# A change to a kernel

A Trainium2 kernel in raw Bass. Each change is traced through the code before it is run; then its result is given, and at the end why.

## The inputs

The reference program's inputs, by name, type and shape:

~~~text
L0_attn_x: float32 [4, 2048, 512]
L0_attn_norm_w: float32 [512]
L0_attn_in_proj_w: float32 [2320, 512]
L0_attn_conv_w: float32 [1280, 4]
L0_attn_conv_b: float32 [1280]
L0_attn_dt_bias: float32 [16]
L0_attn_A_log: float32 [16]
L0_attn_D: float32 [16]
L0_attn_gnorm_w: float32 [1024]
L0_attn_out_proj_w: float32 [512, 1024]
L0_ffn_w_router: float32 [512, 64]
L0_ffn_b_router: float32 [64]
L0_ffn_we_gate: float32 [64, 512, 256]
L0_ffn_we_up: float32 [64, 512, 256]
L0_ffn_we_down: float32 [64, 256, 512]
L0_ffn_ws_gate: float32 [512, 256]
L0_ffn_ws_up: float32 [512, 256]
L0_ffn_ws_down: float32 [256, 512]
L0_c: float32 [4, 512]
L0_wmod: float32 [512, 3072]
~~~

## The kernel

This version passes the check below. Parts that the changes do not touch are left out, as marked.

~~~python
import concourse.bass as bass
from concourse import mybir
from contextlib import ExitStack
FP32 = mybir.dt.float32
FP32R = mybir.dt.float32r
BF16 = mybir.dt.bfloat16
I32 = mybir.dt.int32
U32 = mybir.dt.uint32
ALU = mybir.AluOpType
ACT = mybir.ActivationFunctionType
AX = mybir.AxisListType
P = 128
BATCH, SEQ, DM = 4, 2048, 512
# ... lines 14 to 16 left out
KD = DM // P
DI = 1024
KI = DI // P
NH, HD = 16, 64
NE = 10
TAPS = 4
DIN = 2 * DI + 2 * P + NH
EXPERTS, TOPK, FF = 64, 8, 256
# ... lines 25 to 35 left out
ROW = DM + EXPERTS
KEY = 1 << 20
# ... lines 38 to 41 left out
NACC = 2
def wait_apart(eng, sem, value, passed):
    eng.wait_ge(sem, value)
    eng.sem_inc(passed, 1)
def at_least(eng, sem, value):
    if isinstance(value, int) and value <= 0:
        return
    eng.wait_ge(sem, value)
class Order:
    def __init__(self, eng, sem, per):
        self.eng, self.sem, self.per = eng, sem, per
    def begin(self, chunk):
        self.base, self.n = chunk * self.per, 0
    def mark(self, ins):
        ins.then_inc(self.sem, 1)
        self.n += 1
        return self.n
    def wait(self, n=None):
        self.eng.wait_ge(self.sem, self.base + (self.n if n is None else n))
    def wait_apart(self, passed):
        wait_apart(self.eng, self.sem, self.base + self.n, passed)
    def end(self):
        assert self.n == self.per, (self.n, self.per)
def program(nc, x, c_t, w_mod, w_in, conv_w, conv_b, dt_bias, a_log, d_skip, norm_w, gnorm_w,
# ... lines 66 to 73 left out
    with ExitStack() as top:
        sems = {}
        def sem(name):
            sems[name] = nc.alloc_semaphore(name=name)
            return sems[name]
        def tile(stack, name, shape, dt=FP32):
            return stack.enter_context(nc.sbuf_tensor(name, shape, dt))
        bank = [top.enter_context(nc.psum_tensor(f"bank{i}", [P, 1024], FP32)) for i in range(4)]
        def half(i):
            return bank[i // 2][:, (i % 2) * 512:(i % 2) * 512 + 512]
        ident = tile(top, "ident", [P, P])
        tri = tile(top, "tri", [P, P])
# ... lines 86 to 89 left out
        nbase = tile(top, "nbase", [P, EXPERTS])
        mixer(nc, top, sem, tile, bank, half, locals())
        passed = sems.pop("passed")
# ... lines 93 to 96 left out
        sems["passed"] = passed
        route_tables = tables(nc, top, sem, tile, bank, half, locals())
        ff = feed_forward(nc, top, tile)
        experts(nc, top, sem, tile, bank, half, locals(), route_tables, ff)
        combine(nc, top, sem, tile, bank, half, locals(), ff)
def mixer(nc, top, sem, tile, bank, half, env):
# ... lines 103 to 109 left out
    ident, tri, tri_strict, ones, iota_e, iota_p, nbase = (env[k] for k in (
        "ident", "tri", "tri_strict", "ones", "iota_e", "iota_p", "nbase"))
    with ExitStack() as ph:
        def sb(name, shape, dt=FP32):
            return tile(ph, name, shape, dt)
        mod = sb("mod", [P, 2, 5, DM])
        w_in = sb("w_in", [P, KD, DIN])
        w_out = sb("w_out", [P, KI, DM])
        conv_w = sb("conv_w", [P, NE, TAPS])
        conv_b = sb("conv_b", [P, NE])
        dt_bias = sb("dt_bias", [P, NH])
        a_neg = sb("a_neg", [P, NH])
        d_skip = sb("d_skip", [P, NH])
        norm_w = sb("norm_w", [P, KD])
        gnorm_w = sb("gnorm_w", [P, KI])
        w_router = sb("w_router", [P, KD, EXPERTS])
# ... lines 126 to 132 stand in the diff
        tri_bf = sb("tri_bf", [P, P], BF16)
        ones_bf = sb("ones_bf", [P, P], BF16)
        s_zero = sem("s_zero")
# ... lines 136 to 138 left out
        s_const = sem("s_const")
# ... lines 140 to 144 left out
        with ExitStack() as st:
# ... lines 146 to 161 left out
            with nc.Block() as block:
                @block.sync
                def _(sp):
# ... lines 165 to 172 left out
                    sp.dma_start(list_dram.rearrange("(p m j) a -> p m (j a)", p=P, m=LREP),
                                 pad_id[:].unsqueeze(1).to_broadcast([P, LREP, P])).then_inc(s_list, 16)
# ... lines 175 to 183 left out
                def _(pool):
                    nc.gpsimd.memset(ident[:], 0.0).then_inc(s_const, 1)
                    nc.gpsimd.memset(tri[:], 1.0).then_inc(s_const, 1)
                    nc.gpsimd.memset(tri_strict[:], 1.0).then_inc(s_const, 1)
                    nc.gpsimd.memset(ones[:], 1.0).then_inc(s_const, 1)
                    nc.gpsimd.memset(starts[:], 1.0).then_inc(s_const, 1)
                    nc.gpsimd.memset(ends[:], 1.0).then_inc(s_const, 1)
# ... lines 191 to 197 stand in the diff
                                            base=0, pattern=[[-1, P]], channel_multiplier=1).then_inc(s_const, 1)
                    nc.gpsimd.affine_select(out=tri[:], in_=tri[:], compare_op=ALU.is_ge, fill=0.0,
                                            base=0, pattern=[[1, P]], channel_multiplier=-1).then_inc(s_const, 1)
                    nc.gpsimd.affine_select(out=tri_strict[:], in_=tri_strict[:], compare_op=ALU.is_gt, fill=0.0,
                                            base=0, pattern=[[1, P]], channel_multiplier=-1).then_inc(s_const, 1)
                    nc.gpsimd.memset(starts[:].rearrange("p (b c) -> p b c", b=BATCH)[:, :, 0:1], 0.0).then_inc(s_const, 1)
                    nc.gpsimd.memset(ends[:].rearrange("p (b c) -> p b c", b=BATCH)[:, :, CPB - 1:CPB], 0.0).then_inc(s_const, 1)
# ... lines 205 to 218 left out
                    pool.wait_ge(s_const, 16)
                    nc.gpsimd.tensor_copy(tri_bf[:], tri_strict[:]).then_inc(s_const, 1)
                @block.scalar
                def _(act):
                    act.wait_ge(s_const, 8)
                    act.dma_start(h2_dram[TOKENS:TOKENS + P, :], zeros[:]).then_inc(s_zero, 16)
                    for dram in acc_dram:
                        act.dma_start(dram.rearrange("(p n) d -> p n d", p=P),
                                      zeros[:, 0:DM].unsqueeze(1).to_broadcast([P, TOKENS // P + 1, DM])).then_inc(s_zero, 16)
# ... lines 228 to 233 left out
                    for k in range(KD):
                        nc.scalar.activation(w_in[:, k, 0:DIN // 2], w_in[:, k, 0:DIN // 2], ACT.Copy,
                                             scale=norm_w[:, k:k + 1]).then_inc(s_act_set, 1)
                    for k in range(KI):
                        nc.scalar.activation(w_out[:, k, :], w_out[:, k, :], ACT.Copy,
                                             scale=gnorm_w[:, k:k + 1]).then_inc(s_act_set, 1)
# ... lines 240 to 250 left out
                def _(dve):
# ... lines 252 to 285 left out
                            dve.wait_ge(s_mod, n + 5)
                            nc.vector.tensor_tensor(row, mod_abs[:], mod_sign[:], ALU.mult).then_inc(s_mod, 1)
                            n += 6
# ... lines 289 to 294 stand in the diff
        st1 = sb("st1", [P, 6])
        mv1 = sb("mv1", [P, 2])
        ve1 = sb("ve1", [P, 1])
# ... lines 298 to 301 left out
        junk = sb("junk", [P, DI], mybir.dt.bfloat16)
        ssq = sb("ssq", [P, 1])
        rre = sb("rre", [P, 1])
# ... lines 305 to 314 stand in the diff
        sp_r = sb("sp_r", [P, NH])
        sp_s = sb("sp_s", [P, NH])
        sp_q = sb("sp_q", [P, NH])
        sp_p = sb("sp_p", [P, NH])
        sp_m = sb("sp_m", [P, NH])
        dt = sb("dt", [P, NH])
# ... lines 321 to 327 stand in the diff
        x1s = sb("x1s", [P, DI])
        x2s = sb("x2s", [P, DI])
        lm = sb("lm", [P, NH * P])
        tmp_s = sb("tmp_s", [P, DI])
        y = sb("y", [P, DI])
# ... lines 333 to 335 left out
        y_t = sb("y_t", [P, KI, P])
# ... lines 337 to 358 left out
        picked = sb("picked", [P, EXPERTS], BF16)
# ... lines 360 to 362 left out
        key = sb("key", [P, EXPERTS])
        kmax = sb("kmax", [P, 8])
        w_raw = sb("w_raw", [P, PARTS, WP])
        w_hi = sb("w_hi_m", [P, PARTS, WP], FP32R)
        pos = sb("pos", [P, 2, TOPK], I32)
        x_in = [sem("x_in0"), sem("x_in1")]
        x1_st = [sem("x1_st0"), sem("x1_st1")]
        h2_st = [sem("h2_st0"), sem("h2_st1")]
        list_st = [sem("list_st0"), sem("list_st1")]
        w_ld = [sem(f"w_ld{i}") for i in range(PARTS)]
# ... lines 373 to 379 stand in the diff
                 "hn2_done h2_half h2_done h2T_ps h2T_sb rt_ps rt_th sc_done picked_done rank_ps rank_done pos_done "
                 "dve_sp ln1_var ln1_rs ln2_var ln2_rs rr_var r2_var dve_e dve_f dve_b dve_t1 dve_t2 dve_l wd_done w_hi w_lo").split()
        S = {n: sem(n) for n in names}
# ... lines 383 to 387 left out
        def col(t, chunk):
            if isinstance(chunk, int):
                return t[:, chunk:chunk + 1]
            return t[:, bass.ds(chunk, 1)]
        def rows_of(dram, chunk):
# ... lines 393 to 398 stand in the diff
            return t.unsqueeze(2).to_broadcast([P, t.shape[1], w])
        def steps(eng, step, between={}):
            def one(s):
# ... lines 402 to 411 left out
        def split_hi(act, j, i):
            act.wait_ge(w_ld[i], 16 * (j + 1))
            nc.scalar.copy(w_hi[:, i, :], w_raw[:, i, :]).then_inc(S["w_hi"], 1)
        def split_lo(dve, j, i):
            dve.wait_ge(S["w_hi"], PARTS * j + i + 1)
            nc.vector.tensor_tensor(w_raw[:, i, :].bitcast(FP32R), w_raw[:, i, :],
                                    w_hi[:, i, :].bitcast(FP32), ALU.subtract).then_inc(S["w_lo"], 1)
# ... lines 419 to 426 left out
        with nc.Block() as block:
# ... lines 428 to 466 left out
            def _(pool):
# ... lines 468 to 529 left out
                for p in range(2):
                    pool.wait_ge(list_st[p], 16 * TOPK * NCH // 2)
            @block.scalar
            def _(act):
                def step(e, f, c, t, q, p, ws):
                    if ws is not None:
                        split_hi(act, ws, 0)
                    if c is not None:
                        act.wait_ge(S["dt_done"], c + 1)
# ... lines 539 to 544 left out
                        at_least(act, S["x1s_done"], c)
                        at_least(act, S["yadd_done"], c)
                        nc.scalar.copy(xt[:], bank[1][:]).then_inc(S["xt_sb"], 1)
                        act.wait_ge(S["small_sb"], c + 1)
                        at_least(act, S["yoff_sb"], c)
                        at_least(act, S["x2s_done"], c)
                        nc.scalar.activation(eacs[:], acs[:], ACT.Exp).then_inc(S["exps"], 1)
                        at_least(act, S["states_ps"], c)
# ... lines 553 to 599 stand in the diff
                        nc.scalar.activation(trt[:], half(4)[:, RT:RT + EXPERTS], ACT.Tanh, scale=0.5).then_inc(S["rt_th"], 1)
                    if e is not None:
# ... lines 602 to 604 left out
                    if f is not None:
                        act.wait_ge(S["dt_abs"], f + 1)
                        nc.scalar.activation(sp_u[:], sp_a[:], ACT.Exp, scale=-1.0).then_inc(S["dt_u"], 1)
# ... lines 608 to 635 stand in the diff
                def step(e, f, c, t, q, p, ws):
                    if c is not None:
                        pe.wait_ge(S["xbc_done"], c + 1)
                        at_least(pe, S["rank_done"], c - 1)
                        at_least(pe, S["yadd_done"], c)
                        for i in range(KI):
                            last = nc.tensor.transpose(bank[1][:, i * P:(i + 1) * P], xbc[:, p, i, :], ident[:])
                        last.then_inc(S["xtok_ps"], 1)
                        at_least(pe, S["yT_sb"], c)
                        pe.wait_ge(S["dt_done"], c + 1)
# ... lines 646 to 648 left out
                        nc.tensor.matmul(half(4)[:, 2 * P + NH:2 * P + 2 * NH], ones[:], dta[:], start=True, stop=True).then_inc(S["small_ps"], 1)
                        at_least(pe, S["x1_done"], c)
                        for j in range(2):
# ... lines 652 to 655 left out
                            for i in range(2):
                                at = j * DI + i * 512
                                last = nc.tensor.matmul(dst[:, i * 512:(i + 1) * 512], above[:], lm[:, at:at + 512], start=True, stop=True)
                            last.then_inc(S["rows_ps"], 1)
                    if f is not None:
                        pe.wait_ge(S["xr_done"], f + 1)
                        at_least(pe, S["gz_done"], 2 * f - 1)
                        for k in range(KD):
                            last = nc.tensor.transpose(half(0)[:, k * P:(k + 1) * P], xr[:, k * P:(k + 1) * P], ident[:])
# ... lines 665 to 681 stand in the diff
                        pe.wait_ge(S["h2_done"], t + 1)
                        pe.wait_ge(S["yT_sb"], t + 1)
                        for k in range(KD):
# ... lines 685 to 704 stand in the diff
                        pe.wait_ge(S["x2s_done"], c + 1)
                        for j in range(2):
# ... lines 707 to 725 stand in the diff
                        pe.wait_ge(S["y_done"], c + 1)
                        pe.wait_ge(S["state_done"], c + 1)
# ... lines 728 to 751 stand in the diff
                tt, ts, stt = nc.vector.tensor_tensor, nc.vector.tensor_scalar, nc.vector.scalar_tensor_tensor
                SERIES, SERIES_IN_ROUTE = 11, 9
                def softplus_series(f, n):
                    if f is None:
                        return
                    if n == 0:
                        dve.wait_ge(S["dt_u"], f + 1)
                        done = ts(sp_r[:], sp_u[:], 2.0, None, ALU.add)
                    else:
                        softplus.wait()
# ... lines 762 to 765 left out
                    elif n == 3:
                        done = tt(sp_q[:], sp_s[:], sp_s[:], ALU.mult)
                    elif n == 4:
                        done = ts(sp_p[:], sp_q[:], 1.0 / 15, 1.0 / 13, ALU.mult, ALU.add)
                    elif n == 5:
                        done = tt(sp_p[:], sp_p[:], sp_q[:], ALU.mult)
                    elif n > 5:
                        done = stt(out=sp_p[:], in0=sp_p[:], scalar=1.0 / (11, 9, 7, 5, 3)[n - 6], in1=sp_q[:],
# ... lines 774 to 779 stand in the diff
                        split_lo(dve, ws, 0)
# ... lines 781 to 787 stand in the diff
                        tt(acs[:, 2 * NH:3 * NH], acs[:, NH:2 * NH], acs[:, 0:NH], ALU.subtract).then_inc(S["small_sb"], 1)
                    if c is not None:
                        dve.wait_ge(S["xt_sb"], c + 1)
                        dve.wait_ge(S["dt_done"], c + 1)
                        at_least(dve, S["x2s_done"], c)
                        tt(heads(x1s[:]), heads(xt[:]), per_head(dt[:]), ALU.mult).then_inc(S["x1s_done"], 1)
# ... lines 794 to 808 stand in the diff
                        early.mark(nc.vector.bn_stats(st1[:], xin[:, p, :]))
                        at_least(dve, S["ln1_stat"], e)
                        early.wait_apart(passed)
                        early.mark(nc.vector.bn_aggr(mv1[:], st1[:]))
                        early.wait()
                        ts(ve1[:], mv1[:, 1:2], LN_EPS, None, ALU.add).then_inc(S["ln1_var"], 1)
                        early.end()
# ... lines 816 to 839 stand in the diff
                    if c is not None:
                        dve.wait_ge(S["yoff_ps"], c + 1)
                        at_least(dve, S["yT_ps"], c)
                        at_least(dve, S["ssq2_done"], c)
                        tt(heads(y[:]), heads(bank[3][:]), per_head(eacs[:, 0:NH]), ALU.mult).then_inc(S["yoff_sb"], 1)
                        dve.wait_ge(S["states_ps"], c + 1)
                        dve.wait_ge(S["tmps_done"], c + 1)
                        tt(state[:], tmp_s[:], bank[2][:], ALU.add).then_inc(S["state_done"], 1)
                    if c is not None:
                        dve.wait_ge(S["ydiag_ps"], c + 1)
                        dve.wait_ge(S["yoff_sb"], c + 1)
                        back.mark(tt(y[:], y[:], bank[1][:], ALU.add))
                        back.wait()
                        dve.wait_ge(S["xd_done"], c + 1)
# ... lines 854 to 860 stand in the diff
                        ts(sc[:], trt[:], 0.5, 0.5, ALU.mult, ALU.add).then_inc(S["sc_done"], 1)
                        dve.wait_ge(S["sc_done"], t + 1)
                        route.mark(tt(swb[:], sc[:], b_router[:], ALU.add))
                        series(0)
                        route.wait_apart(passed)
# ... lines 866 to 868 left out
                        route.wait()
                        route.mark(tt(gs[:], g8[:, :, 0], g8[:, :, 1], ALU.add))
                        series(1)
                        route.wait_apart(passed)
                        route.mark(nc.vector.max(out=gmax[:], in_=gs[:]))
                        series(2)
                        route.wait_apart(passed)
                        route.mark(nc.vector.max_index(out=gidx[:], in_max=gmax[:], in_values=gs[:]))
                        series(3)
                        route.wait()
                        route.mark(nc.vector.tensor_copy(gidf[:], gidx[:]))
                        series(4)
                        route.wait()
                        route.mark(tt(gcmp[:], iota_e[:, 0:GROUPS].unsqueeze(2).to_broadcast([P, GROUPS, TOPG]),
                                      gidf[:, 0:TOPG].unsqueeze(1).to_broadcast([P, GROUPS, TOPG]), ALU.is_equal))
                        route.wait()
                        route.mark(nc.vector.tensor_reduce(gmask[:], gcmp[:], AX.X, ALU.max))
                        series(5)
                        route.wait()
                        route.mark(tt(heads(ms[:], GROUPS, 8), heads(swb[:], GROUPS, 8), per_head(gmask[:], 8), ALU.mult))
                        route.wait_apart(passed)
# ... lines 890 to 898 left out
                        route.wait()
                        route.mark(nc.vector.tensor_reduce(wsum[:], wd[:], AX.X, ALU.add))
                        route.end()
                    if f is not None:
                        dve.wait_ge(S["conv_th"], f + 1)
                        stt(out=xbc[:, 1 - p, :, :].rearrange("p n t -> p (n t)"), in0=xbc[:, 1 - p, :, :].rearrange("p n t -> p (n t)"),
                            scalar=1.0, in1=acc[:].rearrange("p n t -> p (n t)"), op0=ALU.add, op1=ALU.mult).then_inc(S["xbc_done"], 1)
# ... lines 906 to 908 left out
                    if t is not None:
                        place.begin(t)
                        route.wait(13)
                        place.mark(ts(winv[:], wsum[:], 1e-20, None, ALU.add))
                        place.wait()
                        place.mark(nc.vector.reciprocal(winv[:], winv[:]))
                        place.wait()
                        at_least(dve, h2_st[1 - p], 16 * (t // 2))
                        ts(h2[:, 1 - p, DM:ROW], wd[:], winv[:], 0.5 * ROUTED_SCALE, ALU.mult, ALU.mult).then_inc(S["wd_done"], 1)
                    if f is not None:
                        softplus.wait()
                        softplus.end()
                        stt(out=sp_m[:], in0=sp_p[:], scalar=1.0, in1=sp_s[:], op0=ALU.add, op1=ALU.mult)
                        ts(sp_r[:], sp_x[:], 0.0, None, ALU.max).then_inc(S["dve_sp"], 1)
                        dve.wait_ge(S["dve_sp"], 2 * f + 1)
                        stt(out=dt[:], in0=sp_m[:], scalar=2.0, in1=sp_r[:], op0=ALU.mult, op1=ALU.add).then_inc(S["dve_sp"], 1)
                        dve.wait_ge(S["dve_sp"], 2 * f + 2)
                        at_least(dve, S["rows_ps"], 2 * f)
# ... lines 927 to 947 stand in the diff
                        dve.wait_ge(S["out_ps"], c + 1)
                        dve.wait_ge(S["xg_done"], c + 1)
# ... lines 950 to 952 left out
                        back.mark(stt(out=x1[:, p, :], in0=half(7), scalar=r2[:], in1=modrow(G_A, c), op0=ALU.mult, op1=ALU.mult))
                        back.wait()
                        tt(x1[:, p, :], x1[:, p, :], xg[:, p, :], ALU.add).then_inc(S["x1_done"], 1)
# ... lines 956 to 958 left out
                        back.wait_apart(passed)
                        back.mark(nc.vector.bn_aggr(mv2[:], st2[:]))
# ... lines 961 to 966 stand in the diff
    E = EXPERTS
    HB = NBLK // 2
# ... lines 969 to 971 left out
    with ExitStack() as st:
        def sb(name, shape, dt=FP32):
            return tile(st, name, shape, dt)
# ... lines 975 to 1001 left out
        with nc.Block() as block:
# ... lines 1003 to 1015 left out
            def _(dve):
                own = Order(dve, s_own, 0)
                own.begin(0)
                tt, ts = nc.vector.tensor_tensor, nc.vector.tensor_scalar
# ... lines 1020 to 1080 left out
        last = nc.tensor.matmul(acc, a, b, start=(i == 0), stop=(i == len(terms) - 1))
    return last
def feed_forward(nc, top, tile):
    def sb(name, shape, dt=FP32):
        return tile(top, name, shape, dt)
# ... lines 1086 to 1089 left out
WSLOTS = 3
def experts(nc, top, sem, tile, bank, half, env, tab, ff):
    ident, h2_dram, acc_dram = env["ident"], env["h2_dram"], env["acc_dram"]
    hi_dram, lo_dram = env["hi_dram"], env["lo_dram"]
    SLOTS, YSLOTS = 8, 4
    passed = env["sems"]["passed"]
# ... lines 1096 to 1099 left out
    with ExitStack() as st:
        def sb(name, shape, dt=FP32):
            return tile(st, name, shape, dt)
# ... lines 1103 to 1106 left out
        w_in = [sem(f"w_in{i}") for i in range(WSLOTS)]
# ... lines 1108 to 1110 left out
        S = {n: sem("e_" + n) for n in names}
# ... lines 1112 to 1128 left out
        with nc.Block() as block:
# ... lines 1130 to 1220 left out
            def _(act):
                def step(b, q):
# ... lines 1223 to 1238 left out
                    if valid(prev):
# ... lines 1240 to 1243 left out
                        nc.scalar.activation(y[:, r % YSLOTS, :], half(6 + r % 2), ACT.Copy,
                                             scale=xg_flat[:, bass.ds(e + (r * ROW + DM), 1)]).then_inc(S["y_sb"], 1)
# ... lines 1246 to 1274 left out
def combine(nc, top, sem, tile, bank, half, env, ff):
# ... lines 1276 to 1279 left out
    SLOTS = 4
    with ExitStack() as st:
        def sb(name, shape, dt=FP32):
            return tile(st, name, shape, dt)
# ... lines 1284 to 1286 left out
        acc = [sb(f"acc_c{i}", [P, SLOTS, DM]) for i in range(NACC)]
# ... lines 1288 to 1294 left out
        S = {n: sem("c_" + n) for n in names}
# ... lines 1296 to 1477 left out
~~~

## The check

Each version is built for the chip and then run in the instruction-level simulator with its race detector on. The run must end, and the outputs must be finite and agree with the reference within bounds. A version can fail by a data race, a semaphore race, a deadlock, NaN or inf, wrong values, a read of memory that it has not written, or a refusal by the build. The simulator fills memory that was never written with NaN and refuses most reads of bytes that still belong to an earlier tile. The race detector takes semaphore waits and drains, with what follows from them, as order. Queue order serves between TensorE's matmuls and transposes, except in the row-tile case below; on another engine it does not order a compute instruction's write after an earlier compute instruction's read, whatever the distance. It also counts as data races, when nothing orders them, two engines on one PSUM bank and 32-partition quadrant, reads included; two matmuls from different row tiles of one tiling mode into one bank and quadrant; and two Pool instructions in which different Q7 cores both read or both write the same 16 partitions, the cores being counted from each operand's start partition. A wait on an engine's compute instruction covers its earlier compute instructions. Most reads of SBUF or PSUM bytes last written under another tensor's name are refused, padding included.

## Change 1, to the kernel above

~~~diff
--- before.py
+++ after.py
@@ -126,7 +126,7 @@
         b_router = sb("b_router", [P, EXPERTS])
         starts = sb("starts", [P, NCH])
         ends = sb("ends", [P, NCH])
-        raw = sb("raw", [P, 2, NE, TAPS - 1 + P])
+        xn_t = sb("xn_t", [P, KD, TAPS - 1 + P])
         state = sb("state", [P, DI])
         tok_id = sb("tok_id", [P, 2], I32)
         zeros = sb("zeros", [P, ROW])
@@ -191,7 +191,7 @@
                     nc.gpsimd.memset(state[:], 0.0).then_inc(s_const, 1)
                     nc.gpsimd.memset(zeros[:], 0.0).then_inc(s_const, 1)
                     nc.gpsimd.memset(ones_bf[:], 1.0).then_inc(s_const, 1)
-                    nc.gpsimd.memset(raw[:], 0.0).then_inc(s_const, 1)
+                    nc.gpsimd.memset(xn_t[:], 0.0).then_inc(s_const, 1)
                     nc.gpsimd.memset(minus_half[:], -0.5).then_inc(s_const, 1)
                     pool.wait_ge(s_const, 11)
                     nc.gpsimd.affine_select(out=ident[:], in_=ident[:], compare_op=ALU.not_equal, fill=1.0,
@@ -289,6 +289,8 @@
                     dve.wait_ge(s_mod, n)
                     nc.vector.tensor_copy(mod_abs[:, 0:1], mod_row[:, 0, 0:1]).then_inc(s_setup, 1)
         RT = 3 * P
+        XGROUPS = 4
+        OLD = TAPS - 1
         passed = sem("passed")
         SH_A, SC_A, G_A, SH_B, SC_B = range(5)
         xin = sb("xin", [P, 2, DM])
@@ -305,10 +307,9 @@
         rr = sb("rr", [P, 1])
         xr = sb("xr", [P, DM])
         xg = sb("xg", [P, 2, DM])
-        xn_t = sb("xn_t", [P, KD, P])
         acc = sb("acc", [P, NE, P])
         xbc = sb("xbc", [P, 2, NE, P])
-        gz = sb("gz", [P, DI])
+        gz = sb("gz", [P, 2, DI])
         sp_x = sb("sp_x", [P, NH])
         sp_a = sb("sp_a", [P, NH])
         sp_u = sb("sp_u", [P, NH])
@@ -321,7 +322,6 @@
         dta = sb("dta", [P, NH])
         xt = sb("xt", [P, DI])
         btok = sb("btok", [P, P])
-        gm = sb("gm", [P, P])
         acs = sb("acs", [P, 3 * NH])
         eacs = sb("eacs", [P, 3 * NH])
         etk = sb("etk", [P, NH])
@@ -373,7 +373,7 @@
         w_st = [sem(f"w_st{i}") for i in range(PARTS)]
         s_mod2 = sem("s_mod2")
         names = ("ln1_stat hn_done h_half h_done ssq_done rr_done xr_done xg_half xg_done "
-                 "xnT_ps xnT_sb xbc_ps raw_sb carry tap0 conv_done conv_th xbc_done dt_raw dt_abs dt_u dt_done "
+                 "xnT_ps xnT_sb xbc_ps carry tap0 taps conv_th xbc_done dt_raw dt_abs dt_u dt_done "
                  "z_ps z_th gz_done xtok_ps xt_sb small_ps small_sb exps btok_sb etk_done rows_ps l_in "
                  "l_exp m_done x1s_done x2s_done tmps_done xd_done yoff_ps yoff_sb states_ps state_done "
                  "ydiag_ps yadd_done y_done ssq2_done r2_done yT_ps yT_sb out_ps x1_done ln2_stat "
@@ -393,6 +393,10 @@
             if isinstance(chunk, int):
                 return dram[chunk * P:(chunk + 1) * P, :]
             return dram[bass.ds(chunk * P, P), :]
+        def group(g):
+            return range(3 * g, min(3 * g + 3, NE))
+        def raw_of(i):
+            return half((1, 0, 6, 7)[i // 3])[:, i % 3 * (OLD + P):(i % 3 + 1) * (OLD + P)]
         def heads(t, n=NH, w=HD):
             return t.rearrange("p (h w) -> p h w", h=n)
         def per_head(t, w=HD):
@@ -553,47 +557,37 @@
                         nc.scalar.activation(btok[:], half(4)[:, P:2 * P], ACT.Copy, scale=col(ends, c)).then_inc(S["btok_sb"], 1)
                     if f is not None:
                         act.wait_ge(S["xnT_ps"], f + 1)
-                        at_least(act, S["z_ps"], 2 * f)
-                        nc.scalar.copy(xn_t[:].rearrange("p k t -> p (k t)"), half(0)).then_inc(S["xnT_sb"], 1)
+                        act.wait_ge(S["carry"], f + 1)
+                        nc.scalar.copy(xn_t[:, :, OLD:], half(0).rearrange("p (k t) -> p k t", k=KD)).then_inc(S["xnT_sb"], 1)
+                    if c is not None:
+                        for j in range(2):
+                            act.wait_ge(S["rows_ps"], 2 * c + j + 1)
+                            nc.scalar.activation(lm[:, j * DI:(j + 1) * DI], (bank[3] if j == 0 else bank[1])[:], ACT.Exp).then_inc(S["l_exp"], 1)
                     if t is not None:
                         act.wait_ge(S["ln2_stat"], t + 1)
                         at_least(act, S["h2_done"], t)
                         nc.scalar.activation(hn2[:], x1[:, 1 - p, :], ACT.Identity, bias=nm2[:], scale=rs2[:]).then_inc(S["hn2_done"], 1)
-                    if c is not None:
-                        for j in range(2):
-                            act.wait_ge(S["rows_ps"], 2 * c + j + 1)
-                            nc.scalar.activation(lm[:, j * DI:(j + 1) * DI], (bank[3] if j == 0 else bank[1])[:], ACT.Exp).then_inc(S["l_exp"], 1)
-                    def projections(g):
-                        act.wait_ge(S["xbc_ps"], 3 * f + g + 1)
-                        n = (4, 4, 2)[g]
-                        nc.scalar.copy(raw[:, 1 - p, 4 * g:4 * g + n, TAPS - 1:],
-                                       half(1 - g % 2)[:, 0:n * P].rearrange("p (n t) -> p n t", n=n)).then_inc(S["raw_sb"], 1)
                     def first_tap(g):
-                        act.wait_ge(S["raw_sb"], 3 * f + g + 1)
+                        act.wait_ge(S["xbc_ps"], XGROUPS * f + g + 1)
                         at_least(act, S["xbc_done"], f)
-                        for i in range(4 * g, min(4 * g + 4, NE)):
-                            last = nc.scalar.activation(acc[:, i, :], raw[:, 1 - p, i, 0:P], ACT.Identity,
+                        for i in group(g):
+                            last = nc.scalar.activation(acc[:, i, :], raw_of(i)[:, 0:P], ACT.Identity,
                                                         bias=conv_b[:, i:i + 1], scale=conv_w[:, i, 0:1])
                         last.then_inc(S["tap0"], 1)
                     if f is not None:
-                        act.wait_ge(S["carry"], f + 1)
-                        projections(0)
                         first_tap(0)
-                    if f is not None:
-                        projections(1)
                         first_tap(1)
                     if e is not None:
                         act.wait_ge(S["ln1_stat"], e + 1)
                         at_least(act, S["h_done"], e)
                         nc.scalar.activation(hn[:], xin[:, p, :], ACT.Identity, bias=nm1[:], scale=rs1[:]).then_inc(S["hn_done"], 1)
                     if f is not None:
-                        projections(2)
+                        first_tap(2)
+                        first_tap(3)
                     if t is not None:
                         act.wait_ge(S["h2T_ps"], t + 1)
                         at_least(act, S["rt_ps"], t)
                         nc.scalar.copy(h2_t[:].rearrange("p k t -> p (k t)"), half(5)).then_inc(S["h2T_sb"], 1)
-                    if f is not None:
-                        first_tap(2)
                     if t is not None:
                         act.wait_ge(S["rt_ps"], t + 1)
                         at_least(act, S["sc_done"], t)
@@ -608,28 +602,28 @@
                     if ws is not None:
                         split_hi(act, ws, 1)
                     if f is not None:
-                        act.wait_ge(S["conv_done"], f + 1)
+                        act.wait_ge(S["taps"], XGROUPS * (f + 1))
                         at_least(act, S["yoff_ps"], f - 1)
                         nc.scalar.activation(xbc[:, 1 - p, :, :], acc[:], ACT.Tanh).then_inc(S["conv_th"], 1)
                     if e is not None:
                         act.wait_ge(S["rr_done"], e + 1)
                         at_least(act, S["xnT_ps"], e)
                         nc.scalar.activation(xr[:], h[:], ACT.Copy, scale=rr[:]).then_inc(S["xr_done"], 1)
+                    if f is not None:
+                        act.wait_ge(S["z_ps"], 2 * f + 1)
+                        at_least(act, S["y_done"], f - 1)
+                        nc.scalar.activation(gz[:, 1 - p, 0:512], half(0), ACT.Tanh, scale=0.5).then_inc(S["z_th"], 1)
+                    if f is not None:
+                        act.wait_ge(S["z_ps"], 2 * f + 2)
+                        nc.scalar.activation(gz[:, 1 - p, 512:1024], half(1), ACT.Tanh, scale=0.5).then_inc(S["z_th"], 1)
+                    if c is not None:
+                        act.wait_ge(S["yT_ps"], c + 1)
+                        at_least(act, S["out_ps"], c)
+                        nc.scalar.copy(y_t[:].rearrange("p k t -> p (k t)"), bank[2][:]).then_inc(S["yT_sb"], 1)
                     if c is not None:
                         act.wait_ge(S["y_done"], c + 1)
                         at_least(act, S["r2_done"], c)
                         nc.scalar.activation(junk[:], y[:], ACT.Square, accum_out=ssq2[:]).then_inc(S["ssq2_done"], 1)
-                    if f is not None:
-                        act.wait_ge(S["z_ps"], 2 * f + 1)
-                        at_least(act, S["y_done"], f)
-                        nc.scalar.activation(gz[:, 0:512], half(0), ACT.Tanh, scale=0.5).then_inc(S["z_th"], 1)
-                    if f is not None:
-                        act.wait_ge(S["z_ps"], 2 * f + 2)
-                        nc.scalar.activation(gz[:, 512:1024], half(1), ACT.Tanh, scale=0.5).then_inc(S["z_th"], 1)
-                    if c is not None:
-                        act.wait_ge(S["yT_ps"], c + 1)
-                        at_least(act, S["out_ps"], c)
-                        nc.scalar.copy(y_t[:].rearrange("p k t -> p (k t)"), bank[2][:]).then_inc(S["yT_sb"], 1)
                 steps(act, step)
             @block.tensor
             def _(pe):
@@ -665,17 +659,17 @@
                         last.then_inc(S["xnT_ps"], 1)
                         pe.wait_ge(S["xnT_sb"], f + 1)
                         at_least(pe, S["gz_done"], 2 * f)
-                        for g in range(3):
-                            if g == 2:
-                                pe.wait_ge(S["raw_sb"], 3 * f + 1)
-                            for i in range((4, 4, 2)[g]):
-                                m = DI + (4 * g + i) * P
+                        for g in range(XGROUPS):
+                            if g == 2 and c is not None:
+                                pe.wait_ge(S["l_exp"], 2 * c + 1)
+                            for i in group(g):
+                                m = DI + i * P
                                 for k in range(KD):
-                                    last = nc.tensor.matmul(half(1 - g % 2)[:, i * P:(i + 1) * P], w_in[:, k, m:m + P],
+                                    last = nc.tensor.matmul(raw_of(i), w_in[:, k, m:m + P],
                                                             xn_t[:, k, :], start=(k == 0), stop=(k == KD - 1))
-                            if g == 2:
+                            if g == XGROUPS - 1:
                                 for k in range(KD):
-                                    last = nc.tensor.matmul(half(1)[:, 2 * P:2 * P + NH], xn_t[:, k, :],
+                                    last = nc.tensor.matmul(half(7)[:, 2 * P:2 * P + NH], xn_t[:, k, OLD:],
                                                             w_in[:, k, DIN - NH:DIN], start=(k == 0), stop=(k == KD - 1))
                             last.then_inc(S["xbc_ps"], 1)
                     if t is not None:
@@ -685,20 +679,23 @@
                             last = nc.tensor.transpose(half(5)[:, k * P:(k + 1) * P], h2[:, 1 - p, k * P:(k + 1) * P], ident[:])
                         last.then_inc(S["h2T_ps"], 1)
                     if c is not None:
-                        pe.wait_ge(S["l_exp"], 2 * c + 1)
-                        at_least(pe, S["state_done"], c)
-                        for j in range(2):
-                            last = nc.tensor.matmul(bank[3][:, j * 512:(j + 1) * 512], xbc[:, p, 9, :],
-                                                    state[:, j * 512:(j + 1) * 512], start=True, stop=True)
-                        last.then_inc(S["yoff_ps"], 1)
                         pe.wait_ge(S["btok_sb"], c + 1)
                         pe.wait_ge(S["small_sb"], c + 1)
                     if t is not None:
                         pe.wait_ge(S["h2T_sb"], t + 1)
+                        if c is not None:
+                            pe.wait_ge(S["m_done"], 2 * c + 2)
                         for k in range(KD):
                             last = nc.tensor.matmul(half(4)[:, RT:RT + EXPERTS], h2_t[:, k, :], w_router[:, k, :],
                                                     start=(k == 0), stop=(k == KD - 1))
                         last.then_inc(S["rt_ps"], 1)
+                    if c is not None:
+                        pe.wait_ge(S["x1s_done"], c + 1)
+                        pe.wait_ge(S["m_done"], 2 * c + 2)
+                        for hh in range(NH):
+                            last = nc.tensor.matmul(bank[1][:, hh * HD:(hh + 1) * HD], lm[:, hh * P:(hh + 1) * P],
+                                                    x1s[:, hh * HD:(hh + 1) * HD], start=True, stop=True)
+                        last.then_inc(S["ydiag_ps"], 1)
                     if c is not None:
                         if t is not None:
                             pe.wait_ge(S["rt_th"], t + 1)
@@ -707,19 +704,22 @@
                             last = nc.tensor.matmul(bank[2][:, j * 512:(j + 1) * 512], btok[:],
                                                     x2s[:, j * 512:(j + 1) * 512], start=True, stop=True)
                         last.then_inc(S["states_ps"], 1)
-                        pe.wait_ge(S["x1s_done"], c + 1)
-                        pe.wait_ge(S["m_done"], 2 * c + 2)
-                        for hh in range(NH):
-                            last = nc.tensor.matmul(bank[1][:, hh * HD:(hh + 1) * HD], lm[:, hh * P:(hh + 1) * P],
-                                                    x1s[:, hh * HD:(hh + 1) * HD], start=True, stop=True)
-                        last.then_inc(S["ydiag_ps"], 1)
+                    if c is not None:
+                        if f is None:
+                            pe.wait_ge(S["l_exp"], 2 * c + 1)
+                        else:
+                            pe.wait_ge(S["taps"], XGROUPS * (f + 1))
+                            pe.wait_ge(S["dt_raw"], f + 1)
+                        at_least(pe, S["state_done"], c)
+                        for j in range(2):
+                            last = nc.tensor.matmul(bank[3][:, j * 512:(j + 1) * 512], xbc[:, p, 9, :],
+                                                    state[:, j * 512:(j + 1) * 512], start=True, stop=True)
+                        last.then_inc(S["yoff_ps"], 1)
                     if f is not None:
                         for j in range(2):
-                            pe.wait_ge(S["raw_sb"], 3 * f + 2 + j)
-                            if j == 1:
-                                pe.wait_ge(S["dt_raw"], f + 1)
+                            pe.wait_ge(S["taps"], XGROUPS * f + 2 - j)
                             for k in range(KD):
-                                last = nc.tensor.matmul(half(j), xn_t[:, k, :], w_in[:, k, j * 512:(j + 1) * 512],
+                                last = nc.tensor.matmul(half(j), xn_t[:, k, OLD:], w_in[:, k, j * 512:(j + 1) * 512],
                                                         start=(k == 0), stop=(k == KD - 1))
                             last.then_inc(S["z_ps"], 1)
                     if c is not None:
@@ -728,24 +728,24 @@
                         for i in range(KI):
                             last = nc.tensor.transpose(bank[2][:, i * P:(i + 1) * P], y[:, i * P:(i + 1) * P], ident[:])
                         last.then_inc(S["yT_ps"], 1)
+                    if c is not None:
+                        pe.wait_ge(S["yT_sb"], c + 1)
+                        pe.wait_ge(S["yoff_sb"], c + 1)
+                        for i in range(KI):
+                            last = nc.tensor.matmul(half(7), y_t[:, i, :], w_out[:, i, :], start=(i == 0), stop=(i == KI - 1))
+                        last.then_inc(S["out_ps"], 1)
                     if t is not None:
                         pe.wait_ge(S["picked_done"], t + 1)
                         if c is not None:
                             pe.wait_ge(S["yadd_done"], c + 1)
                         nc.tensor.matmul(half(2)[:, 0:EXPERTS], tri_bf[:], picked[:], start=True, stop=True)
                         nc.tensor.matmul(half(2)[:, EXPERTS:2 * EXPERTS], ones_bf[:], picked[:], start=True, stop=True).then_inc(S["rank_ps"], 1)
-                    if c is not None:
-                        pe.wait_ge(S["yT_sb"], c + 1)
-                        pe.wait_ge(S["yoff_sb"], c + 1)
-                        for i in range(KI):
-                            last = nc.tensor.matmul(half(7), y_t[:, i, :], w_out[:, i, :], start=(i == 0), stop=(i == KI - 1))
-                        last.then_inc(S["out_ps"], 1)
                 steps(pe, step)
             @block.vector
             def _(dve):
                 early = Order(dve, S["dve_e"], 2)
                 softplus = Order(dve, S["dve_f"], 11)
-                conv = Order(dve, S["dve_l"], 4 * (TAPS - 1) - 1)
+                conv = Order(dve, S["dve_l"], 4 * (TAPS - 2))
                 back = Order(dve, S["dve_b"], 5)
                 route = Order(dve, S["dve_t1"], 13)
                 place = Order(dve, S["dve_t2"], 5)
@@ -774,6 +774,9 @@
                                    op0=ALU.add, op1=ALU.mult)
                     softplus.mark(done)
                 def step(e, f, c, t, q, p, ws):
+                    if f is not None:
+                        at_least(dve, S["z_ps"], 2 * f)
+                        ts(xn_t[:, :, 0:OLD], xn_t[:, :, P:P + OLD], col(starts, f), None, ALU.mult).then_inc(S["carry"], 1)
                     def series(n):
                         softplus_series(f, n)
                     if ws is not None:
@@ -781,7 +784,7 @@
                     if c is not None:
                         back.begin(c)
                         dve.wait_ge(S["small_ps"], c + 1)
-                        tt(gm[:], half(4)[:, 0:P], tri[:], ALU.mult)
+                        tt(half(4)[:, 0:P], half(4)[:, 0:P], tri[:], ALU.mult)
                         at_least(dve, S["exps"], c)
                         back.mark(nc.vector.tensor_copy(acs[:, 0:2 * NH], half(4)[:, 2 * P:2 * P + 2 * NH]))
                         back.wait()
@@ -794,15 +797,11 @@
                         dve.wait_ge(S["exps"], c + 1)
                         at_least(dve, S["tmps_done"], c)
                         ts(etk[:], eacs[:, NH:2 * NH], col(ends, c), None, ALU.mult).then_inc(S["etk_done"], 1)
-                    if f is not None:
-                        at_least(dve, S["raw_sb"], 3 * f)
-                        ts(raw[:, 1 - p, :, 0:TAPS - 1], raw[:, p, :, P:P + TAPS - 1], col(starts, f), None,
-                           ALU.mult).then_inc(S["carry"], 1)
                     if c is not None:
                         for j in range(2):
                             dve.wait_ge(S["l_exp"], 2 * c + j + 1)
                             tt(heads(lm[:, j * DI:(j + 1) * DI], 8, P), heads(lm[:, j * DI:(j + 1) * DI], 8, P),
-                               gm[:].unsqueeze(1).to_broadcast([P, 8, P]), ALU.mult).then_inc(S["m_done"], 1)
+                               half(4)[:, 0:P].unsqueeze(1).to_broadcast([P, 8, P]), ALU.mult).then_inc(S["m_done"], 1)
                     if e is not None:
                         early.begin(e)
                         dve.wait_ge(x_in[p], 16 * (e // 2 + 1))
@@ -816,24 +815,22 @@
                     if f is not None:
                         conv.begin(f)
                         for g in range(2):
-                            dve.wait_ge(S["raw_sb"], 3 * f + (1, 3)[g])
-                            dve.wait_ge(S["tap0"], 3 * f + (1, 3)[g])
-                            cuts = ((0, 2, 4), (4, 7, NE))[g]
                             for k in range(1, TAPS):
                                 for hf in range(2):
-                                    if k > 1:
-                                        conv.wait(2 * (TAPS - 1) * g + 2 * (k - 2) + hf + 1)
-                                    for i in range(cuts[hf], cuts[hf + 1]):
-                                        last = stt(out=acc[:, i, :], in0=raw[:, 1 - p, i, k:k + P], scalar=conv_w[:, i, k:k + 1],
+                                    if k == 1:
+                                        dve.wait_ge(S["tap0"], XGROUPS * f + 2 * g + hf + 1)
+                                    else:
+                                        conv.wait(2 * (TAPS - 2) * g + 2 * (k - 2) + hf + 1)
+                                    for i in group(2 * g + hf):
+                                        last = stt(out=acc[:, i, :], in0=raw_of(i)[:, k:k + P], scalar=conv_w[:, i, k:k + 1],
                                                    in1=acc[:, i, :], op0=ALU.mult, op1=ALU.add)
-                                    if (g, k, hf) == (1, TAPS - 1, 1):
-                                        last.then_inc(S["conv_done"], 1)
+                                    if k == TAPS - 1:
+                                        last.then_inc(S["taps"], 1)
                                     else:
                                         conv.mark(last)
-                            if g == 0:
+                            if g == 1:
                                 softplus.begin(f)
-                                dve.wait_ge(S["raw_sb"], 3 * f + 3)
-                                tt(sp_x[:], half(1)[:, 2 * P:2 * P + NH], dt_bias[:], ALU.add).then_inc(S["dt_raw"], 1)
+                                tt(sp_x[:], half(7)[:, 2 * P:2 * P + NH], dt_bias[:], ALU.add).then_inc(S["dt_raw"], 1)
                                 dve.wait_ge(S["dt_raw"], f + 1)
                                 stt(out=sp_a[:], in0=sp_x[:], scalar=-1.0, in1=sp_x[:], op0=ALU.mult, op1=ALU.max).then_inc(S["dt_abs"], 1)
                         conv.end()
@@ -854,7 +851,7 @@
                         tt(y[:], y[:], xt[:], ALU.add).then_inc(S["yadd_done"], 1)
                         dve.wait_ge(S["yadd_done"], c + 1)
                         dve.wait_ge(S["gz_done"], 2 * c + 2)
-                        tt(y[:], y[:], gz[:], ALU.mult).then_inc(S["y_done"], 1)
+                        tt(y[:], y[:], gz[:, p, :], ALU.mult).then_inc(S["y_done"], 1)
                     if t is not None:
                         route.begin(t)
                         dve.wait_ge(S["rt_th"], t + 1)
@@ -927,21 +924,8 @@
                         tt(dta[:], dt[:], a_neg[:], ALU.mult).then_inc(S["dt_done"], 1)
                         for j in range(2):
                             dve.wait_ge(S["z_th"], 2 * f + j + 1)
-                            stt(out=gz[:, j * 512:(j + 1) * 512], in0=gz[:, j * 512:(j + 1) * 512], scalar=1.0,
+                            stt(out=gz[:, 1 - p, j * 512:(j + 1) * 512], in0=gz[:, 1 - p, j * 512:(j + 1) * 512], scalar=1.0,
                                 in1=half(j), op0=ALU.add, op1=ALU.mult).then_inc(S["gz_done"], 1)
-                    if t is not None:
-                        dve.wait_ge(S["rank_ps"], t + 1)
-                        place.mark(stt(out=key[:], in0=half(2)[:, 0:EXPERTS], scalar=-1.0, in1=nbase[:], op0=ALU.mult, op1=ALU.add))
-                        tt(nbase[:], nbase[:], half(2)[:, EXPERTS:2 * EXPERTS], ALU.subtract).then_inc(S["rank_done"], 1)
-                        at_least(dve, list_st[1 - p], 16 * TOPK * (t // 2))
-                        ts(tok_id[:, 1 - p:2 - p], tok_id[:, 1 - p:2 - p], 2.0 * P, None, ALU.add)
-                        place.wait()
-                        place.mark(tt(key[:], key[:], picked[:], ALU.mult))
-                        place.wait_apart(passed)
-                        place.mark(nc.vector.max(out=kmax[:], in_=key[:]))
-                        place.wait()
-                        place.end()
-                        ts(pos[:, 1 - p, :], kmax[:], -1.0, float(KEY), ALU.mult, ALU.add).then_inc(S["pos_done"], 1)
                     if ws is not None:
                         split_lo(dve, ws, 1)
                     if c is not None:
@@ -961,6 +945,19 @@
                         back.wait()
                         back.end()
                         ts(ve2[:], mv2[:, 1:2], LN_EPS, None, ALU.add).then_inc(S["ln2_var"], 1)
+                    if t is not None:
+                        dve.wait_ge(S["rank_ps"], t + 1)
+                        place.mark(stt(out=key[:], in0=half(2)[:, 0:EXPERTS], scalar=-1.0, in1=nbase[:], op0=ALU.mult, op1=ALU.add))
+                        tt(nbase[:], nbase[:], half(2)[:, EXPERTS:2 * EXPERTS], ALU.subtract).then_inc(S["rank_done"], 1)
+                        at_least(dve, list_st[1 - p], 16 * TOPK * (t // 2))
+                        ts(tok_id[:, 1 - p:2 - p], tok_id[:, 1 - p:2 - p], 2.0 * P, None, ALU.add)
+                        place.wait()
+                        place.mark(tt(key[:], key[:], picked[:], ALU.mult))
+                        place.wait_apart(passed)
+                        place.mark(nc.vector.max(out=kmax[:], in_=key[:]))
+                        place.wait()
+                        place.end()
+                        ts(pos[:, 1 - p, :], kmax[:], -1.0, float(KEY), ALU.mult, ALU.add).then_inc(S["pos_done"], 1)
                 steps(dve, step)
 def tables(nc, top, sem, tile, bank, half, env):
     ident, tri, ones, nbase, list_dram = (env[k] for k in ("ident", "tri", "ones", "nbase", "list_dram"))
~~~

### Trace

1. Hunks in order.
- `raw` is removed. `xn_t` becomes [P, 4, 131] and takes the setup memset.
- `XGROUPS = 4`, `OLD = 3`. `gz` gets two slots. `gm`, `raw_sb` and `conv_done` go, `taps` comes.
- `group(g)` gives {0,1,2}, {3,4,5}, {6,7,8}, {9}. `raw_of(i)` is 131 columns of half 1, 0, 6 or 7.
- ScalarE: the copy into `xn_t[:, :, OLD:]` waits on `carry`. `first_tap` reads PSUM. The `lm` Exp moves before `hn2`. The Tanh waits on `taps`. The `gz` slot is 1-p. The Square moves last.
- TensorE: projections go into `raw_of(i)`, dt into `half(7)[:, 256:272]`. The router waits on `m_done`. The order becomes ydiag, states, yoff, z. The out matmul comes before rank.
- VectorE: the carry runs on `xn_t` first, the mask is kept in place in `half(4)[:, 0:P]`, the taps read PSUM, and the rank block moves to the end.

2. Shapes and legality. A group spans 3·131 = 393 columns, 1572 bytes, inside one bank. Offsets 524 and 1048 bytes are 4-byte aligned. In half 7, tile 9 takes columns 0 to 130 and dt takes 256 to 271. The Trainium skill, "PSUM — Partial Sum Buffer", says a starting matmul clears the bank's bits but not its data. Each accumulation over k finishes before the next starts, so finished tiles survive. The same page allows VectorE one PSUM tensor input: the mask, the `lm` multiply and the taps each have one. SBUF loses about 10.5 KB with `raw` and gains 4 KB with `gz`. The carry is now a projection of three carried `xn_t` columns; the matmul is linear, so the values agree, and `starts` zeroes them at a batch start.

3. Counts. `conv.per` = 4·2 = 8, and marks fall at k = 1, 2 for 2 hf and 2 g, which gives 8. For g=0, k=2 waits on marks 1, 2 and k=3 on 3, 4. For g=1 the waits are 5, 6, then 7, 8. Each names the same group's previous tap. `taps`, `tap0` and `xbc_ps` each rise by 4 per f: for f=0, `tap0` waits are 1 to 4 and the Tanh waits on 4; for f=5 they are 21 to 24 and 24. All can be reached.

4. `xn_t` carry. It reads columns 128 to 130 and writes 0 to 2. At f=0 it reads memset zeros under the name `xn_t`. The old carry had no wait at f=0 either, and the setup is a separate block. For f>0, `z_ps ≥ 2f` follows TensorE's reads for f-1 and, through `xnT_sb`, ScalarE's copy. The next copy waits on `carry ≥ f+1`, which replaces the dropped `z_ps` wait. TensorE follows through `xnT_sb`, so the chain closes.

5. Step indices. `rows_ps ≥ 2f` before the `dta` write, and `dt_done ≥ c+1` at the start of the step, put f = c+1. The slots 1-p put t = c-1.

6. Halves 0 and 1. Does group 1 overwrite half 0 while the transposes are being copied? `xnT_sb ≥ f+1` precedes it. Group 0 in half 1 follows `gz_done ≥ 2f`. The z matmul j=0 (half 0) waits on `taps ≥ 4f+2`, the last tap of group 1. For j=1 (half 1) the wait is `4f+1`, group 0. ScalarE finishes a group before VectorE starts it (`tap0`), and ScalarE then reads other banks. No pair is open here.

7. Halves 6 and 7 (bank[3]). The rows matmul is after `x1_done ≥ c`. Its destination lines are left out; the Exp reads bank[3] for j=0. Groups 2 and 3 wait on `l_exp ≥ 2c+1`. At f=0, c is None and nothing precedes. The dt matmul comes before the fourth `xbc_ps` increment, so `first_tap(3)` follows it. VectorE's dt read follows `tap0 ≥ 4f+4`. The yoff matmul waits on `taps ≥ 4(f+1)` and `dt_raw ≥ f+1`. The out matmul waits on `yoff_sb`. The bank's sequence is ordered throughout.

8. The mask in `half(4)[:, 0:P]`. Is the `lm` multiply ordered after the unmarked write? The following copy is marked and `back.wait()` follows, and a wait covers earlier instructions. The next chunk's matmuls into half 4 come after ydiag's `m_done ≥ 2c+2`. The router write waits on the same value.

9. Half 4 has a second reader. ScalarE reads `half(4)[:, P:2 * P]` for `btok`, and VectorE now reads `half(4)[:, 0:P]` at both `lm` multiplies. Does anything keep them apart?
- `btok` follows `small_sb ≥ c+1`, so it comes after the mask write and the `acs` copy.
- The multiplies wait on `l_exp ≥ 2c+j+1`. On ScalarE the order is `btok`, the `xn_t` copy, then the Exps, so that wait covers `btok`.
- The `trt` Tanh follows `rt_ps ≥ t+1`, which follows `m_done ≥ 2c+2`.
- The next mask write follows `small_ps`, whose matmuls come after TensorE's `rt_th ≥ t+1` wait.
All four pairs close.

10. Half 5 and bank[2]. Router, `rt_th`, states, yT and `yT_sb` keep their relative order. The states matmul follows the router's `h2T_sb` wait, so the half 5 copy is done.

11. bank[1]. ydiag follows `m_done ≥ 2c+2`, hence the j=1 Exp, and `x1s_done`, hence the `xt` copy. Rank(t) follows `yadd_done`. VectorE reads half 2 at the end of step c and raises `rank_done` to t+1 = c. The next step's transposes wait on `rank_done ≥ (c+1)-1 = c`, which matches.

12. `gz` and `y`. The Tanh for f writes the slot last read by `y_done` of chunk f-2, whose count is f-1, as waited. The read waits on `gz_done ≥ 2c+2`. The Square keeps its `y_done` and `r2_done` waits.

13. Deadlock, within one step.
- TensorE waits on `xnT_sb`, which needs the carry at VectorE's top, which needs only the previous step's `z_ps`.
- h2T precedes the router. It needs `h2_done`, which comes from left-out lines after `hn2`; `hn2` needs only the Exps ahead of it.
- VectorE reaches `m_done` before the taps, which need `tap0` and so `xbc_ps`, issued before the router. `first_tap(2)` and `first_tap(3)` precede the `h2T` copy.
- States needs `x2s_done`, whose producer is left out, as are the Pool waits. It previously came after the router too.
- yoff and z need `taps`, which precede VectorE's `yoff_ps` wait.
- yT needs `y_done`, which needs no ScalarE work after `trt`. The `z_th` waits need `z_ps`, issued before yT.
- The out matmul needs `yT_sb`. VectorE's x1 block and the Square's `ssq2_done` follow, then rank, then the place block.
The printed lines show no cycle.

14. Forecast. No printed line yields a fault. The riskiest new access is VectorE's late read of `half(4)[:, 0:P]` beside ScalarE and the router on that bank. `dve.wait_ge(S["l_exp"], 2 * c + j + 1)` and `pe.wait_ge(S["m_done"], 2 * c + 2)` close it. The remaining risk lies in left-out Pool and r2 lines meeting the new order. A pass is expected.

Verdict before the run: it passes the check (chance of passing: 70 in 100).

### Result

The version passed the check. It also gave the right result on a Trainium2 chip.

## Why change 1 passed

A near version failed with a data race:

~~~text
PsumBankConflict: PSUM bank conflict (core 0): Activation READ(bank3) and the earlier DVE READ(bank3) both use PSUM bank 7, partitions 0-31, and nothing orders them: the earlier instruction is DVE instruction #53 and engine Activation is only synchronized with DVE instructions through #34.
Prior Instruction I-21631 : DVE TensorTensor wait:S[xbc_ps]>=4 out=[dt.float32@sp_x_set:[[16, 128], [1, 16]]] in=[dt.float32@bank3_set+768:[[1024, 128], [1, 16]], dt.float32@dt_bias_set:[[16, 128], [1, 16]]] op=AluOpType.add  update:S[dt_raw]++1
[cut]
~~~

From that version to this one:

~~~diff
--- before.py
+++ after.py
@@ -584,10 +584,9 @@
                     if f is not None:
                         first_tap(2)
+                        first_tap(3)
                     if t is not None:
                         act.wait_ge(S["h2T_ps"], t + 1)
                         at_least(act, S["rt_ps"], t)
                         nc.scalar.copy(h2_t[:].rearrange("p k t -> p (k t)"), half(5)).then_inc(S["h2T_sb"], 1)
-                    if f is not None:
-                        first_tap(3)
                     if t is not None:
                         act.wait_ge(S["rt_ps"], t + 1)
@@ -685,4 +684,6 @@
                     if t is not None:
                         pe.wait_ge(S["h2T_sb"], t + 1)
+                        if c is not None:
+                            pe.wait_ge(S["m_done"], 2 * c + 2)
                         for k in range(KD):
                             last = nc.tensor.matmul(half(4)[:, RT:RT + EXPERTS], h2_t[:, k, :], w_router[:, k, :],
@@ -828,7 +829,6 @@
                                     else:
                                         conv.mark(last)
-                            if g == 0:
+                            if g == 1:
                                 softplus.begin(f)
-                                dve.wait_ge(S["xbc_ps"], XGROUPS * (f + 1))
                                 tt(sp_x[:], half(7)[:, 2 * P:2 * P + NH], dt_bias[:], ALU.add).then_inc(S["dt_raw"], 1)
                                 dve.wait_ge(S["dt_raw"], f + 1)
~~~

The change puts conv group 3 and the dt projection in one PSUM bank: `raw_of(9)` is columns 0 to 130 of `half(7)`, and dt is `half(7)[:, 2 * P:2 * P + NH]`. ScalarE reads the first in `first_tap(3)`. VectorE reads the second into `sp_x`.

The deciding rule comes from the Trainium skill, "PSUM — Partial Sum Buffer", and the message applies the same rule: two engines on one bank and quadrant can collide when nothing orders them, reads included, even at disjoint columns.

In the near version the `sp_x` read stood under `if g == 0:` behind `dve.wait_ge(S["xbc_ps"], XGROUPS * (f + 1))`. That wait orders it after TensorE's matmuls but not after `first_tap(3)`, which is released by the same value. The message shows I-21631 with `xbc_ps>=4` (f = 0) at offset 768 = 512 + 256 of bank3, which is bank 7. The ScalarE instruction is cut from the message. Of the ScalarE reads of bank 7 printed in `mixer`, the Exp of `bank[3]` follows matmuls that TensorE issues after its `dt_done ≥ c+1` wait, which leaves `first_tap(3)`.

The passing version moves the read under `if g == 1:`. It then follows `dve.wait_ge(S["tap0"], XGROUPS * f + 2 * g + hf + 1)`, which at g = 1, hf = 1 is 4f + 4, the increment on `first_tap(3)`. That wait also covers the dt matmul, so the `xbc_ps` wait could go. Before the change ScalarE copied the projections to `raw`, and `raw_sb ≥ 3f + 3` kept the dt read behind that copy.

The trace in hindsight. Step 7 decided it: "VectorE's dt read follows `tap0 ≥ 4f+4`" is the order the near version lacked.

Step 13 is false in "`hn2` needs only the Exps ahead of it": it also waits on `ln2_stat ≥ t+1` and `h2_done ≥ t`, whose producers are left out. The counts in steps 2, 3, 6, 11 and 12 recompute correctly.

Step 14 ranked the half 4 pair riskiest; dropping those waits alone is not run, while the bank 7 pair is the one a run shows failing.

Steps 5, 7 and 13 rested on left-out loop, destination and Pool lines. The pass settles those doubts for the check.

To carry over. When a change drops an SBUF copy so that ScalarE and VectorE both read matmul results from PSUM, list every reader of each bank. Check that one reader waits on the other's semaphore, directly or through another engine that has waited on it, since a shared wait on TensorE releases both at once, even at disjoint columns.
